# A change to a kernel

A Trainium2 kernel in Tile for eight cores. Each change is traced through the code before it is run; then its result is given, and at the end why.

## The reference

~~~python
import numpy as np
import jax
import jax.numpy as jnp
def _softmax(x, axis=-1):
    return jax.nn.softmax(x, axis=axis)
def _gelu(x):
    return jax.nn.gelu(x, approximate=True)
def _silu(x):
    return jax.nn.silu(x)
def _sigmoid(x):
    return jax.nn.sigmoid(x)
def _layernorm(x, axis=-1, eps=1e-05):
    m = jnp.mean(x, axis=axis, keepdims=True)
    v = jnp.var(x, axis=axis, keepdims=True)
    return (x - m) / jnp.sqrt(v + eps)
def _scatter_add(tgt, idx, src, axis=0):
    return tgt.at[idx].add(src)
def _segment_sum(src, seg, n):
    return jax.ops.segment_sum(src, seg, n)
kernel_name = 'mk_flamingo_gated_d1_seqx_r4_1dc17b'
def setup_float32(seed: int=0):
    np.random.seed(seed)
    _w = jnp.asarray
    def _rec_inputs():
        import jax
        import jax.numpy as jnp
        _rk = jax.random.key(0)
        x = -0.0002928 + 1 * jax.random.normal(jax.random.fold_in(_rk, 1), (4, 1024, 256), jnp.float32)
        _lenS = 1024 - jax.random.randint(jax.random.fold_in(_rk, 7), (4,), 0, max(1, 1024 // 4) + 1, jnp.int32)
        _lenS2 = 77 - jax.random.randint(jax.random.fold_in(_rk, 8), (4,), 0, max(1, 77 // 4) + 1, jnp.int32)
        _ctx_1024P = jax.random.normal(jax.random.fold_in(_rk, 11), (4, 16, 256), jnp.float32)
        _ctx_1024c = jax.random.dirichlet(jax.random.fold_in(_rk, 511), 0.3 * jnp.ones((16,), jnp.float32), (4, 77))
        _ctx_1024t = jnp.einsum('bsk,bkd->bsd', _ctx_1024c, _ctx_1024P)
        _ctx_1024t = _ctx_1024t * jax.lax.rsqrt(jnp.mean(jnp.square(_ctx_1024t)) + 1e-12) * 0.953939
        ctx_1024 = -1.39393e-06 + 0.999914 * (_ctx_1024t + 0.3 * jax.random.normal(jax.random.fold_in(_rk, 611), (4, 77, 256), jnp.float32))
        _g = jax.random.normal(jax.random.fold_in(_rk, 9001), (2, 1), jnp.float32)
        _g = jnp.sign(_g) * jnp.maximum(jnp.abs(_g), 1.0) + (_g == 0) * 1.0
        g_xattn = _g[0]
        g_ffn = _g[1]
        return (x, ctx_1024, g_xattn, g_ffn)
    x, ctx_1024, g_xattn, g_ffn = _rec_inputs()
    def _L0_xattn_setup():
        import jax, jax.numpy as jnp
        import numpy as np
        import math
        HEADS = 16
        D_MODEL = 256
        D_K = D_MODEL // HEADS
        key = jax.random.key(0)
        ks = jax.random.split(key, 11)
        B, S = (2, 512)
        s = 1.0 / math.sqrt(D_MODEL)
        return {'q': jax.random.normal(ks[0], (B, S, D_MODEL), jnp.float32), 'k': jax.random.normal(ks[1], (B, S, D_MODEL), jnp.float32), 'v': jax.random.normal(ks[2], (B, S, D_MODEL), jnp.float32), 'Wq': jax.random.normal(ks[3], (D_MODEL, D_MODEL), jnp.float32) * s, 'bq': jax.random.normal(ks[4], (D_MODEL,), jnp.float32) * s, 'Wk': jax.random.normal(ks[5], (D_MODEL, D_MODEL), jnp.float32) * s, 'bk': jax.random.normal(ks[6], (D_MODEL,), jnp.float32) * s, 'Wv': jax.random.normal(ks[7], (D_MODEL, D_MODEL), jnp.float32) * s, 'bv': jax.random.normal(ks[8], (D_MODEL,), jnp.float32) * s, 'Wo': jax.random.normal(ks[9], (D_MODEL, D_MODEL), jnp.float32) * s, 'bo': jax.random.normal(ks[10], (D_MODEL,), jnp.float32) * s}
    _L0_xattn_all = _L0_xattn_setup()
    _L0_xattn_in = {k: v for k, v in _L0_xattn_all.items() if k in ('Wq', 'bq', 'Wk', 'bk', 'Wv', 'bv', 'Wo', 'bo')}
    del _L0_xattn_all
    def _L0_ffn_setup():
        import jax, jax.numpy as jnp
        import numpy as np
        EMBED_DIM = 256
        HIDDEN_DIM = 1024
        NUM_EXPERTS = 8
        TOP_K = 2
        key = jax.random.key(0)
        ks = jax.random.split(key, 4)
        std1 = float(np.sqrt(2.0 / EMBED_DIM))
        std2 = float(np.sqrt(2.0 / HIDDEN_DIM))
        x = jax.random.normal(ks[0], (1, 512, EMBED_DIM), dtype=jnp.float32)
        w_router = jax.random.normal(ks[1], (EMBED_DIM, NUM_EXPERTS), dtype=jnp.float32) * 0.02
        w1 = jax.random.normal(ks[2], (NUM_EXPERTS, EMBED_DIM, HIDDEN_DIM), dtype=jnp.float32) * std1
        b1 = jnp.zeros((NUM_EXPERTS, HIDDEN_DIM), dtype=jnp.float32)
        w2 = jax.random.normal(ks[3], (NUM_EXPERTS, HIDDEN_DIM, EMBED_DIM), dtype=jnp.float32) * std2
        b2 = jnp.zeros((NUM_EXPERTS, EMBED_DIM), dtype=jnp.float32)
        return {'x': x, 'w_router': w_router, 'w1': w1, 'b1': b1, 'w2': w2, 'b2': b2}
    _L0_ffn_all = _L0_ffn_setup()
    _L0_ffn_in = {k: v for k, v in _L0_ffn_all.items() if k in ('w_router', 'w1', 'b1', 'w2', 'b2')}
    del _L0_ffn_all
    return {'x': x, 'ctx_1024': ctx_1024, 'g_xattn': g_xattn, 'g_ffn': g_ffn, 'L0_xattn_Wq': _L0_xattn_in['Wq'], 'L0_xattn_bq': _L0_xattn_in['bq'], 'L0_xattn_Wk': _L0_xattn_in['Wk'], 'L0_xattn_bk': _L0_xattn_in['bk'], 'L0_xattn_Wv': _L0_xattn_in['Wv'], 'L0_xattn_bv': _L0_xattn_in['bv'], 'L0_xattn_Wo': _L0_xattn_in['Wo'], 'L0_xattn_bo': _L0_xattn_in['bo'], 'L0_ffn_w_router': _L0_ffn_in['w_router'], 'L0_ffn_w1': _L0_ffn_in['w1'], 'L0_ffn_b1': _L0_ffn_in['b1'], 'L0_ffn_w2': _L0_ffn_in['w2'], 'L0_ffn_b2': _L0_ffn_in['b2']}
def reference_float32(x, ctx_1024, g_xattn, g_ffn, L0_xattn_Wq, L0_xattn_bq, L0_xattn_Wk, L0_xattn_bk, L0_xattn_Wv, L0_xattn_bv, L0_xattn_Wo, L0_xattn_bo, L0_ffn_w_router, L0_ffn_w1, L0_ffn_b1, L0_ffn_w2, L0_ffn_b2):
    import jax
    import jax.numpy as jnp
    def _L0_xattn_ref(q, k, v, Wq, bq, Wk, bk, Wv, bv, Wo, bo):
        import jax, jax.numpy as jnp
        import numpy as np
        import math
        HEADS = 16
        D_MODEL = 256
        D_K = D_MODEL // HEADS
        B, S, _ = q.shape
        def proj(x, W, b):
            y = x @ W.T + b
            return y.reshape(B, -1, HEADS, D_K).transpose(0, 2, 1, 3)
        qh, kh, vh = (proj(q, Wq, bq), proj(k, Wk, bk), proj(v, Wv, bv))
        scores = jnp.abs(jnp.einsum('bhsd,bhtd->bhst', qh, kh) / math.sqrt(D_K))
        attn = jax.nn.softmax(scores, axis=-1)
        out = jnp.einsum('bhst,bhtd->bhsd', attn, vh)
        concat = out.transpose(0, 2, 1, 3).reshape(B, S, D_MODEL)
        return concat @ Wo.T + bo
    def _L0_ffn_ref(x, w_router, w1, b1, w2, b2):
        import jax, jax.numpy as jnp
        import numpy as np
        EMBED_DIM = 256
        HIDDEN_DIM = 1024
        NUM_EXPERTS = 8
        TOP_K = 2
        orig_shape = x.shape
        xf = x.reshape(-1, EMBED_DIM)
        logits = xf @ w_router
        probs = jax.nn.softmax(logits, axis=-1)
        topk_w, topk_idx = jax.lax.top_k(probs, TOP_K)
        mask = jax.nn.one_hot(topk_idx, NUM_EXPERTS, dtype=xf.dtype)
        weights = jnp.sum(topk_w[..., None] * mask, axis=1)
        h = jnp.einsum('te,ieh->tih', xf, w1) + b1
        h = jax.nn.gelu(h)
        out = jnp.einsum('tih,ihe->tie', h, w2) + b2
        out = jnp.sum(out * weights[..., None], axis=1)
        return out.reshape(orig_shape)
    x = x + jnp.tanh(g_xattn[0]) * _L0_xattn_ref(_layernorm(x, axis=-1), ctx_1024, ctx_1024, L0_xattn_Wq, L0_xattn_bq, L0_xattn_Wk, L0_xattn_bk, L0_xattn_Wv, L0_xattn_bv, L0_xattn_Wo, L0_xattn_bo)
    x = x + jnp.tanh(g_ffn[0]) * _L0_ffn_ref(_layernorm(x, axis=-1), L0_ffn_w_router, L0_ffn_w1, L0_ffn_b1, L0_ffn_w2, L0_ffn_b2)
    return x
_drawn_inputs = setup_float32
def setup_float32(seed=0):
    import zlib
    import numpy as np
    out = dict(_drawn_inputs(seed))
    spreads = {'L0_ffn_b1': (0.0, 0.376), 'L0_ffn_b2': (0.0, 0.384)}
    factors = {}
    for name, (base, spread) in spreads.items():
        noise = np.random.default_rng([zlib.crc32(name.encode()), seed]).standard_normal(out[name].shape)
        drawn = base * np.exp(spread * noise) if base else spread * noise
        out[name] = jnp.asarray(drawn.astype(out[name].dtype))
    for name, factor in factors.items():
        out[name] = (out[name] * factor).astype(out[name].dtype)
    return out
def setup_inputs():
    return {k: jnp.asarray(v).astype(jnp.bfloat16) for k, v in setup_float32(0).items()}
def reference(**inputs):
    out = reference_float32(**{k: v.astype(jnp.float32) for k, v in inputs.items()})
    return jax.tree.map(lambda v: v.astype(jnp.bfloat16), out)
~~~

## The kernel

This version passes the check below.

~~~python
import numpy as np
import ml_dtypes
from concourse import mybir, bass
from concourse.libnrt import PhysicalAddress, get_dma_mask_from_physical, logical_to_physical_core_id
F32 = mybir.dt.float32
BF = mybir.dt.bfloat16
I32 = mybir.dt.int32
U32 = mybir.dt.uint32
AF = mybir.ActivationFunctionType
ALU = mybir.AluOpType
AX = mybir.AxisListType
NG = 2
TT = 2
G = 256
CAP = 256
R = 5
def input_shard_spec():
    return {
        "x": (("core_a", "core_b"), "hbm", None),
        "ctx_1024": (("core_a", "core_b"), None, None),
    }
def _consts():
    ident = np.eye(128, dtype=np.float32)
    iota1 = np.tile(np.arange(1, 257, dtype=np.float32), (128, 1))
    tri = np.triu(np.ones((128, 128), np.float32), 1)
    ones = np.ones((128, 128), np.float32)
    mk = (np.arange(128)[:, None] // 16 == np.arange(8)[None, :]).astype(np.float32)
    r = np.arange(640)
    head = np.where(r < 616, r // 77, -1)
    mv = (head[:, None] == np.arange(128)[None, :] // 16).astype(np.float32)
    md = (head[:, None] == np.arange(8)[None, :]).astype(np.float32)
    mvo = np.concatenate([mv, md], 1).reshape(5, 128, 136).transpose(1, 0, 2).reshape(128, 680)
    i8 = np.tile(np.arange(8, dtype=np.float32), (128, 1))
    rest = np.concatenate([iota1, tri, ones, mvo, i8], 1)
    return np.concatenate([ident, mk], 1).astype(ml_dtypes.bfloat16), rest.astype(ml_dtypes.bfloat16)
def kernel(tc, ins, outs):
    nc = tc.nc
    V = nc.vector
    S = nc.scalar
    T = nc.tensor
    PL = nc.gpsimd
    out = outs[0]
    ET = mybir.EngineType
    id_np, rest_np = _consts()
    id_d = nc.inline_tensor(id_np, "k_ident")
    rest_d = nc.inline_tensor(rest_np, "k_rest")
    CW = rest_np.shape[1]
    with (
        tc.sbuf_pool(name="sb", bufs=1) as sb,
        tc.sbuf_pool(name="rot", bufs=2) as rot,
        tc.sbuf_pool(name="rot3", bufs=4) as rot3,
        tc.sbuf_pool(name="fb", bufs=1) as fb,
        tc.psum_pool(name="ps", bufs=1) as ps,
        tc.manual_schedule(engines={ET.PE, ET.Activation, ET.DVE}),
    ):
        banks = [ps.tile([128, 512], F32, name=f"bk{i}") for i in range(8)]
        use = {"list": list(range(8)), "i": 0}
        def phase(lst):
            use["list"], use["i"] = lst, 0
        def view(b, shape, dt):
            n = int(np.prod(shape[1:]))
            ap = banks[b][:] if dt == F32 else banks[b][:].bitcast(dt)
            ap = ap[:, 0:n]
            return ap.rearrange("p (a b) -> p a b", a=shape[1]) if len(shape) == 3 else ap
        def pb(shape, dt):
            b = use["list"][use["i"] % len(use["list"])]
            use["i"] += 1
            return view(b, shape, dt)
        zb = sb.tile([128, 512], BF, name="zb")
        V.memset(zb[:], 0.0)
        mhalf = sb.tile([128, TT], F32, name="mhalf")
        V.memset(mhalf[:], -0.5)
        def busy(n):
            for _ in range(n):
                T.matmul(banks[7][:], lhsT=zb[:, 0:128], rhs=zb[:], start=True, stop=True)
        busy(7)
        x_sb = sb.tile([128, 4, 256], BF, name="x_sb")
        xv = ins["x"][:, :, :].flatten().rearrange("(p t f) -> p t f", p=128, t=4)
        wnat = {}
        for nm in ("Wk", "Wq", "Wv", "Wo"):
            wnat[nm] = sb.tile([128, 2, 256], BF, name=f"{nm}_nat")
        def ldw(nm, eng):
            eng.dma_start(out=wnat[nm][:], in_=ins[f"L0_xattn_{nm}"][:, :].rearrange("(a p) f -> p a f", p=128))
        brow = sb.tile([8, 128], BF, name="brow")
        brow_src = {}
        def ldb(i, eng):
            nm = ("bq", "bk", "bv", "bo")[i]
            eng.dma_start(out=brow[2 * i : 2 * i + 2, :], in_=ins[f"L0_xattn_{nm}"][:].rearrange("(a p) -> a p", a=2))
        c1_sb = sb.tile([128, 136], BF, name="c1_sb")
        ctx_sb = sb.tile([77, 256], BF, name="ctx_sb")
        c_sb = sb.tile([128, CW], BF, name="c_sb")
        g_b = sb.tile([128, 2], BF, name="g_b")
        bo_b = sb.tile([128, 256], BF, name="bo_b")
        wr = sb.tile([128, 2, 8], BF, name="wr")
        nc.scalar.dma_start(out=c1_sb[:], in_=id_d[:, :])
        nc.sync.dma_start(out=x_sb[:, 0:2, :], in_=xv[:, 0:2, :])
        ldb(1, PL)
        nc.scalar.dma_start(out=ctx_sb[:], in_=ins["ctx_1024"][0, :, :])
        ldw("Wk", nc.sync)
        ldb(0, PL)
        ldw("Wq", nc.sync)
        ldb(2, PL)
        ldb(3, PL)
        nc.sync.dma_start(out=x_sb[:, 2:4, :], in_=xv[:, 2:4, :])
        ldw("Wv", nc.sync)
        nc.sync.dma_start(out=c_sb[:], in_=rest_d[:, :])
        PL.dma_start(out=g_b[:, 0:1], in_=ins["g_xattn"][:].partition_broadcast(128))
        PL.dma_start(out=g_b[:, 1:2], in_=ins["g_ffn"][:].partition_broadcast(128))
        ldw("Wo", nc.sync)
        nc.sync.dma_start(out=wr[:], in_=ins["L0_ffn_w_router"][:, :].rearrange("(a p) f -> p a f", p=128))
        nc.sync.dma_start(out=bo_b[:], in_=ins["L0_xattn_bo"][:].partition_broadcast(128))
        warm = sb.tile([128, 2], F32, name="warm")
        S.activation(warm[:], zb[:, 0:2], AF.Exp)
        ident = c1_sb[:, 0:128]
        mk = c1_sb[:, 128:136]
        kblk = sb.tile([128, 2, 640], BF, name="kblk")
        ctxr = sb.tile([128, 2, 640], BF, name="ctxr")
        b1p = sb.tile([128, 1024], BF, name="b1p")
        b2p = sb.tile([128, 256], BF, name="b2p")
        PL.memset(ctxr[:, :, 616:640], 0.0)
        PL.memset(kblk[:, :, 616:640], 0.0)
        PL.memset(b1p[:], 0.0)
        PL.memset(b2p[:], 0.0)
        nc.sync.dma_start(out=b1p[0:8, :], in_=ins["L0_ffn_b1"][:, :])
        nc.sync.dma_start(out=b2p[0:8, :], in_=ins["L0_ffn_b2"][:, :])
        w1a = sb.tile([128, 8, 2, 1024], BF, name="w1a")
        w2a = sb.tile([128, 8, 8, 256], BF, name="w2a")
        w1 = [w1a[:, e] for e in range(8)]
        w2 = [w2a[:, e] for e in range(8)]
        for e in range(8):
            nc.sync.dma_start(out=w1[e], in_=ins["L0_ffn_w1"][e, :, :].rearrange("(a p) f -> p a f", p=128))
            nc.sync.dma_start(out=w2[e], in_=ins["L0_ffn_w2"][e, :, :].rearrange("(a p) f -> p a f", p=128))
        o = 0
        iota1 = c_sb[:, o : o + 256]; o += 256
        tri = c_sb[:, o : o + 128]; o += 128
        ones = c_sb[:, o : o + 128]; o += 128
        mvo = c_sb[:, o : o + 680].rearrange("p (r f) -> p r f", r=5); o += 680
        iota8 = c_sb[:, o : o + 8]; o += 8
        xg = [sb.tile([128, 2, CAP], BF, name=f"xg{i}") for i in range(2)]
        hT = [sb.tile([128, 8, CAP], BF, name=f"hT{i}") for i in range(2)]
        oTa = sb.tile([128, 8 * NG, 2, CAP], BF, name="oTa")
        oT = [oTa[:, i] for i in range(8 * NG)]
        every = sb.tile([128, 8, 1024], BF, name="every")
        def fills():
            for i in range(0, 8 * NG, 2):
                PL.memset(oTa[:, i : i + 2].rearrange("p i f c -> p (i f c)").bitcast(F32), 0.0)
        wT = {nm: sb.tile([128, 2, 256], BF, name=f"{nm}T") for nm in ("Wk", "Wv", "Wq", "Wo")}
        def wtrans(nm, eng=None):
            pt = pb([128, 2, 256], BF)
            for k in range(2):
                for a in range(2):
                    T.transpose(pt[:, k, a * 128 : (a + 1) * 128], wnat[nm][:, a, k * 128 : (k + 1) * 128], ident)
            (V.tensor_copy if eng is V else S.copy)(wT[nm][:], pt[:])
        x1 = sb.tile([128, 4, 256], F32, name="x1")
        xp = sb.tile([128, 4, 256], F32, name="xp")
        xn2b = sb.tile([128, 4, 256], BF, name="xn2b")
        P = sb.tile([128, 4, 8, CAP], BF, name="P")
        fin = sb.tile([128, 4, 256], BF, name="fin")
        cnt = sb.tile([1, NG, 9], I32, name="cnt")
        okc = sb.tile([1, NG], I32, name="okc")
        shift = sb.tile([128, 1], F32, name="shift")
        V.memset(shift[:], -64.0)
        st = {}
        gl = sb.tile([128, 1], BF, name="gl")
        gf = sb.tile([128, 2], F32, name="gf")
        tgx = gf[:, 0:1]
        tgf = gf[:, 1:2]
        bf32 = sb.tile([128, 8], F32, name="bf32")
        bcol = sb.tile([128, 8], BF, name="bcol")
        vo = sb.tile([128, 2, R, 136], BF, name="vo")
        def prep_g1():
            V.tensor_scalar(gf[:], g_b[:], 40.0, None, ALU.min)
            S.activation(gf[:], gf[:], AF.Exp, scale=2.0)
        def prep_g2():
            V.tensor_scalar(gf[:], gf[:], 1.0, None, ALU.add)
            V.reciprocal(gf[:], gf[:])
            V.tensor_scalar(gf[:], gf[:], -2.0, 1.0, ALU.mult, ALU.add)
        kept = {}
        def per_group(g, shape, dt, name):
            if (g, name) not in kept:
                kept[g, name] = sb.tile(shape, dt, name=f"{name}{g}")
            return kept[g, name]
        def rstd_pool(var, tag, g):
            y = per_group(g, [128, TT], F32, f"y{tag}")
            V.tensor_scalar(y[:], var, 1e-5, None, ALU.add)
            PL.tensor_tensor(y[:], y[:], mhalf[:], ALU.pow)
            return y
        def prep_ctx():
            pt = pb([128, 2, 128], BF)
            for k in range(2):
                T.transpose(pt[:, k, 0:77], ctx_sb[:, k * 128 : (k + 1) * 128], ident[0:77, 0:77])
            for k in range(2):
                V.tensor_copy(
                    ctxr[:, k, 0:616].rearrange("p (h t) -> p h t", h=8),
                    pt[:, k, 0:77].unsqueeze(1).to_broadcast([128, 8, 77]),
                )
        def prep_bias():
            pt = pb([128, 8], BF)
            T.transpose(pt[:], brow[:], ident[0:8, 0:8])
            S.copy(bf32[:], pt[:])
            S.copy(bcol[:], pt[:])
        def prep_k():
            kps = pb([128, 2, 128], F32)
            for a in range(2):
                for k in range(2):
                    T.matmul(kps[:, a, 0:77], lhsT=wT["Wk"][:, k, a * 128 : (a + 1) * 128], rhs=ctxr[:, k, 0:77], start=(k == 0), stop=(k == 1))
            st["kps"] = kps
        def prep_kb(a):
            V.scalar_tensor_tensor(
                kblk[:, a, 0:616].rearrange("p (h t) -> p h t", h=8),
                st["kps"][:, a, 0:77].unsqueeze(1).to_broadcast([128, 8, 77]),
                bf32[:, 2 + a : 3 + a],
                mk.unsqueeze(2).to_broadcast([128, 8, 77]),
                ALU.add, ALU.mult,
            )
        def prep_v_mm(a):
            for p, (r0, rn) in enumerate(((0, 4), (4, 1))):
                vps = pb([128, 4, 128], F32)
                for r in range(r0, r0 + rn):
                    for k in range(2):
                        T.matmul(vps[:, r - r0, :], lhsT=ctxr[:, k, r * 128 : (r + 1) * 128], rhs=wT["Wv"][:, k, a * 128 : (a + 1) * 128], start=(k == 0), stop=(k == 1))
                st["vps", a, p] = vps
        def prep_v_ev(a):
            for p, (r0, rn) in enumerate(((0, 4), (4, 1))):
                V.tensor_tensor(vo[:, a, r0 : r0 + rn, 0:128], st["vps", a, p][:, 0:rn, :], mvo[:, r0 : r0 + rn, 0:128], ALU.mult)
        b1c = sb.tile([128, 8, 8], F32, name="b1c")
        def prep_b1():
            pt = pb([128, 8, 128], BF)
            for m in range(8):
                T.transpose(pt[:, m, :], b1p[:, m * 128 : (m + 1) * 128], ident)
            S.copy(b1c[:], pt[:, :, 0:8])
        def prep_c():
            cps = pb([128, 256], F32)
            for k in range(2):
                T.matmul(cps[:], lhsT=bcol[:, 4 + k : 5 + k].to_broadcast([128, 128]), rhs=wT["Wo"][:, k, :], start=(k == 0), stop=(k == 1))
            crow = sb.tile([128, 256], F32, name="crow")
            V.tensor_tensor(crow[:], cps[:], bo_b[:], ALU.add)
            PL.tensor_scalar(crow[:], crow[:], tgx, None, ALU.mult)
            for t in range(4):
                PL.tensor_tensor(xp[:, t, :], crow[:], x_sb[:, t, :], ALU.add)
        worh = sb.tile([128, 2, 8], BF, name="worh")
        worl = sb.tile([128, 2, 8], BF, name="worl")
        swr = sb.tile([128, 8], F32, name="swr")
        cwr = sb.tile([128, 8], F32, name="cwr")
        def prep_r1():
            rps = pb([128, 4, 8], F32)
            for j in range(2):
                for k in range(2):
                    T.matmul(rps[:, j, :], lhsT=wnat["Wo"][:, k, j * 128 : (j + 1) * 128], rhs=wr[:, k, :], start=(k == 0), stop=(k == 1))
            worf = sb.tile([128, 2, 8], F32, name="worf")
            V.tensor_scalar(worf[:], rps[:, 0:2, :], tgx, None, ALU.mult)
            V.tensor_copy(worh[:], worf[:])
            V.tensor_tensor(worl[:], worf[:], worh[:], ALU.subtract)
        def prep_r2():
            rps2 = pb([128, 3, 8], F32)
            for k in range(2):
                T.matmul(rps2[:, 0, :], lhsT=ones, rhs=wr[:, k, :], start=(k == 0), stop=(k == 1))
            for k in range(2):
                T.matmul(rps2[:, 1, :], lhsT=bcol[:, 6 + k : 7 + k].to_broadcast([128, 128]), rhs=wr[:, k, :], start=(k == 0), stop=(k == 1))
            for k in range(2):
                for i, w in enumerate((worh, worl)):
                    T.matmul(rps2[:, 2, :], lhsT=bcol[:, 4 + k : 5 + k].to_broadcast([128, 128]), rhs=w[:, k, :], start=(k == 0 and i == 0), stop=(k == 1 and i == 1))
            cw0 = sb.tile([128, 8], F32, name="cw0")
            V.tensor_copy(swr[:], rps2[:, 0, :])
            V.tensor_copy(cw0[:], rps2[:, 1, :])
            V.scalar_tensor_tensor(cwr[:], cw0[:], tgx, rps2[:, 2, :], ALU.mult, ALU.add)
        def a_ln(g):
            t0 = g * TT
            stt = rot.tile([128, TT, 6], F32, name="st")
            mv = rot.tile([128, TT, 2], F32, name="mv")
            for t in range(TT):
                V.bn_stats(stt[:, t, :], x_sb[:, t0 + t, :])
            for t in range(TT):
                V.bn_aggr(mv[:, t, :], stt[:, t, :])
            st["mv", g] = mv
            st["rs", g] = rstd_pool(mv[:, :, 1], "a", g)
        def a_xn(g):
            t0 = g * TT
            mv, rs = st["mv", g], st["rs", g]
            xn = rot.tile([128, TT, 256], BF, name="xn")
            for t in range(TT):
                V.tensor_scalar(xn[:, t, :], x_sb[:, t0 + t, :], mv[:, t, 0:1], rs[:, t : t + 1], ALU.subtract, ALU.mult)
            st["xn", g] = xn
        def a_xnT(g):
            xn = st["xn", g]
            xnT = rot.tile([128, 2, G], BF, name="xnT")
            pt = pb([128, 2, G], BF)
            for t in range(TT):
                for k in range(2):
                    T.transpose(pt[:, k, t * 128 : (t + 1) * 128], xn[:, t, k * 128 : (k + 1) * 128], ident)
            V.tensor_copy(xnT[:], pt[:])
            st["xnT", g] = xnT
        def a_q(g):
            xnT = st["xnT", g]
            qps = pb([128, 2, G], F32)
            for a in range(2):
                for k in range(2):
                    T.matmul(qps[:, a, :], lhsT=wT["Wq"][:, k, a * 128 : (a + 1) * 128], rhs=xnT[:, k, :], start=(k == 0), stop=(k == 1))
            st["qps", g] = qps
            st["qT", g] = rot.tile([128, 2, G], BF, name="qT")
            st["E", g] = rot.tile([128, 10, G], BF, name="E")
        def a_qe(g, a, eng):
            if eng is V:
                V.tensor_scalar(st["qT", g][:, a, :], st["qps", g][:, a, :], bf32[:, a : a + 1], None, ALU.add)
            else:
                S.activation(st["qT", g][:, a, :], st["qps", g][:, a, :], AF.Identity, bias=bf32[:, a : a + 1])
        def a_s(g, j):
            qT = st["qT", g]
            sp = pb([128, 2, G], F32)
            for i in range(2):
                a, r = divmod(2 * j + i, 5)
                T.matmul(sp[:, i, :], lhsT=kblk[:, a, r * 128 : (r + 1) * 128], rhs=qT[:, a, :], start=True, stop=True)
            st["sp", g, j] = sp
        def a_abs(g, j, eng):
            ab = rot3.tile([128, 2, G], F32, name="ab")
            sp = st["sp", g, j]
            if eng is S:
                S.activation(ab[:], sp[:], AF.Abs)
            else:
                V.tensor_scalar(ab[:].bitcast(I32), sp[:].bitcast(I32), 0x7FFFFFFF, None, ALU.bitwise_and)
            st["ab", g, j] = ab
        def a_exp(g, j):
            S.activation(st["E", g][:, 2 * j : 2 * j + 2, :], st["ab", g, j][:], AF.Exp, scale=0.25, bias=shift[:])
        def a_xT(g, eng):
            t0 = g * TT
            xT = rot.tile([128, 2, G], BF, name="xT")
            pt = pb([128, 2, G], BF)
            for k in range(2):
                for t in range(TT):
                    T.transpose(pt[:, k, t * 128 : (t + 1) * 128], x_sb[:, t0 + t, k * 128 : (k + 1) * 128], ident)
            (V.tensor_copy if eng is V else S.copy)(xT[:], pt[:])
            st["xT", g] = xT
        def a_av(g, t):
            E = st["E", g]
            av = pb([128, 2, 136], F32)
            for a in range(2):
                for r in range(R):
                    T.matmul(av[:, a, :], lhsT=E[:, a * 5 + r, t * 128 : (t + 1) * 128], rhs=vo[:, a, r, :], start=(r == 0), stop=(r == 4))
            st["av", g, t] = av
            if t == 0:
                st["at", g] = rot.tile([128, TT, 256], BF, name="at")
        def a_norm(g, t):
            av = st["av", g, t]
            if t == 0:
                st["rd", g] = rot.tile([128, TT, 2, 8], F32, name="rd")
            rd = st["rd", g][:, t]
            V.reciprocal(rd, av[:, :, 128:136])
            V.tensor_tensor(
                st["at", g][:, t, :].rearrange("p (a h d) -> p a h d", a=2, h=8),
                av[:, :, 0:128].rearrange("p a (h d) -> p a h d", h=8),
                rd.unsqueeze(3).to_broadcast([128, 2, 8, 16]),
                ALU.mult,
            )
        def a_ok(g):
            fl = per_group(g, [128, TT * 16], BF, "fl")
            V.tensor_scalar(fl[:], st["rd", g][:].rearrange("p t a h -> p (t a h)"), 1e-30, 0.0, ALU.is_ge, ALU.is_equal)
            st["fl", g] = fl
        def a_atT(g, eng):
            at = st["at", g]
            atT = per_group(g, [128, 2, G], BF, "atT")
            pt = pb([128, 2, G], BF)
            for t in range(TT):
                for k in range(2):
                    T.transpose(pt[:, k, t * 128 : (t + 1) * 128], at[:, t, k * 128 : (k + 1) * 128], ident)
            (V.tensor_copy if eng is V else S.copy)(atT[:], pt[:])
            st["atT", g] = atT
        def a_o(g):
            xT, atT = st["xT", g], st["atT", g]
            op = pb([128, TT, 256], F32)
            for t in range(TT):
                for k in range(2):
                    T.matmul(op[:, t, :], lhsT=atT[:, k, t * 128 : (t + 1) * 128], rhs=wT["Wo"][:, k, :], start=(k == 0), stop=(k == 1))
            st["op", g] = op
            lp = pb([128, TT, 8], F32)
            for t in range(TT):
                ts = slice(t * 128, (t + 1) * 128)
                mm = [(xT, wr), (atT, worh), (atT, worl)]
                for i, (l_, r_) in enumerate(mm):
                    for k in range(2):
                        T.matmul(lp[:, t, :], lhsT=l_[:, k, ts], rhs=r_[:, k, :], start=(i == 0 and k == 0), stop=(i == 2 and k == 1))
            st["lp", g] = lp
        def a_x1(g):
            t0 = g * TT
            V.scalar_tensor_tensor(x1[:, t0 : t0 + TT, :], st["op", g][:], tgx, xp[:, t0 : t0 + TT, :], ALU.mult, ALU.add)
        def a_u(g):
            u = per_group(g, [128, TT, 8], F32, "u")
            V.tensor_tensor(u[:], st["lp", g][:], cwr[:].unsqueeze(1).to_broadcast([128, TT, 8]), ALU.add)
            st["u", g] = u
        def a_ln2(g):
            t0 = g * TT
            st2 = per_group(g, [128, TT, 6], F32, "st2")
            mv2 = per_group(g, [128, TT, 2], F32, "mv2")
            for t in range(TT):
                V.bn_stats(st2[:, t, :], x1[:, t0 + t, :])
            for t in range(TT):
                V.bn_aggr(mv2[:, t, :], st2[:, t, :])
            st["mv2", g] = mv2
            st["rs2", g] = rstd_pool(mv2[:, :, 1], "b", g)
            nm2 = per_group(g, [128, TT], F32, "nm2")
            V.tensor_scalar(nm2[:], mv2[:, :, 0], -1.0, None, ALU.mult)
            st["nm2", g] = nm2
        def a_top2(g):
            u, nm2 = st["u", g], st["nm2", g]
            m8 = per_group(g, [128, TT, 8], F32, "m8")
            i8 = per_group(g, [128, TT, 8], U32, "i8")
            for t in range(TT):
                V.scalar_tensor_tensor(u[:, t, :], swr[:], nm2[:, t : t + 1], u[:, t, :], ALU.mult, ALU.add)
            for t in range(TT):
                V.max(m8[:, t, :], u[:, t, :])
            for t in range(TT):
                V.max_index(i8[:, t, :], m8[:, t, :], u[:, t, :])
            mask = per_group(g, [128, TT, 8], BF, "mask")
            m12 = per_group(g, [128, TT, 2, 8], BF, "m12")
            V.tensor_tensor(m12[:], iota8.unsqueeze(1).unsqueeze(1).to_broadcast([128, TT, 2, 8]), i8[:, :, 0:2].unsqueeze(3).to_broadcast([128, TT, 2, 8]), ALU.is_equal)
            V.tensor_tensor(mask[:], m12[:, :, 0, :], m12[:, :, 1, :], ALU.add)
            st["m12", g] = m12
            st["m8", g] = m8
            st["mask", g] = mask
        def a_pos_mm(g):
            pp = pb([128, 3, 8], F32)
            m12 = st["m12", g]
            for w, terms in ((0, ((ones, 0), (ones, 1))), (2, ((ones, 0), (tri, 1))), (1, ((tri, 0),))):
                mm = [(l_, m12[:, t, c, :]) for l_, t in terms for c in range(2)]
                for i, (l_, r_) in enumerate(mm):
                    T.matmul(pp[:, w, :], lhsT=l_, rhs=r_, start=(i == 0), stop=(i == len(mm) - 1))
            st["pp", g] = pp
        def a_nmr(g):
            nmr = per_group(g, [128, TT], F32, "nmr")
            V.tensor_tensor(nmr[:], st["nm2", g][:], st["rs2", g][:], ALU.mult)
            st["nmr", g] = nmr
        def a_xn2(g, t, eng):
            t0 = g * TT
            mv2, rs2 = st["mv2", g], st["rs2", g]
            if eng is S:
                S.activation(xn2b[:, t0 + t, :], x1[:, t0 + t, :], AF.Identity, bias=st["nmr", g][:, t : t + 1], scale=rs2[:, t : t + 1])
            else:
                V.tensor_scalar(xn2b[:, t0 + t, :], x1[:, t0 + t, :], mv2[:, t, 0:1], rs2[:, t : t + 1], ALU.subtract, ALU.mult)
        def a_pos(g):
            pp = st["pp", g]
            V.tensor_scalar(cnt[0:1, g, 0:8], pp[0:1, 0, :], 1.0, None, ALU.max)
            V.tensor_reduce(cnt[0:1, g, 8:9], pp[0:1, 0, :], AX.X, ALU.max)
            pos = per_group(g, [128, TT, 8], F32, "pos")
            V.scalar_tensor_tensor(pos[:], pp[:, 1:3, :], 1.0, st["mask", g][:], ALU.add, ALU.mult)
            st["pos", g] = pos
        big = sb.tile([1, NG, 8], U32, name="big")
        def a_big(g):
            c8 = per_group(g, [1, 8], F32, "c8")
            V.max(c8[:], st["pp", g][0:1, 0, :])
            V.max_index(big[0:1, g, :], c8[:], st["pp", g][0:1, 0, :])
        def a_d(g):
            d = per_group(g, [128, TT, 8], F32, "d")
            for t in range(TT):
                V.tensor_scalar(d[:, t, :], st["u", g][:, t, :], st["m8", g][:, t, 0:1], st["rs2", g][:, t : t + 1], ALU.subtract, ALU.mult)
            th = per_group(g, [128, TT, 8], F32, "th")
            S.activation(th[:], d[:], AF.Tanh, scale=0.5)
            st["th", g] = th
        def a_gate(g):
            th = st["th", g]
            ea = per_group(g, [128, TT, 8], F32, "ea")
            eb = per_group(g, [128, TT, 8], F32, "eb")
            V.tensor_scalar(eb[:], th[:], -1.0, 1.0, ALU.mult, ALU.add)
            V.reciprocal(eb[:], eb[:])
            V.scalar_tensor_tensor(ea[:], th[:], 1.0, eb[:], ALU.add, ALU.mult)
            sm = per_group(g, [128, TT], F32, "sm")
            V.tensor_reduce(sm[:], ea[:], AX.X, ALU.add)
            V.reciprocal(sm[:], sm[:])
            V.tensor_scalar(sm[:], sm[:], tgf, None, ALU.mult)
            gate = per_group(g, [128, TT, 8], BF, "gate")
            for t in range(TT):
                V.scalar_tensor_tensor(gate[:, t, :], ea[:, t, :], sm[:, t : t + 1], st["mask", g][:, t, :], ALU.mult, ALU.mult)
            st["gate", g] = gate
        vsr = [V.shape_register(e) for e in range(16)]
        def a_P(g, e):
            t0 = g * TT
            vr = vsr[8 * g + e]
            for t in range(TT):
                if 8 * g + e == 0:
                    V.tensor_scalar(P[:, t0 + t, e, :], iota1, st["pos", g][:, t, e : e + 1], None, ALU.is_equal)
                    continue
                V.tensor_scalar(P[:, t0 + t, e, :].shape_from_register(vr), iota1.shape_from_register(vr), st["pos", g][:, t, e : e + 1], None, ALU.is_equal)
        xps = view(5, [128, 2, CAP], F32)
        ops = view(6, [128, 2, CAP], F32)
        yps = view(7, [128, TT, 256], F32)
        hb = {"i": 0}
        psr = [T.shape_register(e) for e in range(16)]
        zsr = [T.shape_register(16 + e) for e in range(16)]
        asr = [S.shape_register(e) for e in range(16)]
        asr1 = [S.shape_register(16 + e) for e in range(16)]
        def a_true(g):
            qT = st["qT", g]
            ab = fb.tile([128, 8, 77], F32, name="fab")
            mx = fb.tile([128, 8], F32, name="fmx")
            Eb = fb.tile([128, 640], BF, name="fE")
            EbT = fb.tile([128, R, 128], BF, name="fET")
            rf = fb.tile([128, 8], F32, name="frd")
            V.memset(Eb[:, 616:640], 0.0)
            for t in range(TT):
                for a in range(2):
                    for c in range(2):
                        sp = view(3 + c, [128, 308], F32)
                        T.matmul(sp, lhsT=qT[:, a, t * 128 : (t + 1) * 128], rhs=kblk[:, a, c * 308 : c * 308 + 308], start=True, stop=True)
                        S.activation(ab[:, 4 * c : 4 * c + 4, :], sp.rearrange("p (h t) -> p h t", h=4), AF.Abs)
                    V.tensor_reduce(mx[:], ab[:], AX.X, ALU.max)
                    V.tensor_tensor(ab[:], ab[:], mx[:].unsqueeze(2).to_broadcast([128, 8, 77]), ALU.subtract)
                    S.activation(Eb[:, 0:616].rearrange("p (h t) -> p h t", h=8), ab[:], AF.Exp, scale=0.25)
                    pt = view(5, [128, R, 128], BF)
                    for r in range(R):
                        T.transpose(pt[:, r, :], Eb[:, r * 128 : (r + 1) * 128], ident)
                    V.tensor_copy(EbT[:], pt)
                    av = view(6, [128, 136], F32)
                    for r in range(R):
                        T.matmul(av[:, :], lhsT=EbT[:, r, :], rhs=vo[:, a, r, :], start=(r == 0), stop=(r == R - 1))
                    V.reciprocal(rf[:], av[:, 128:136])
                    V.tensor_tensor(
                        st["at", g][:, t, a * 128 : (a + 1) * 128].rearrange("p (h d) -> p h d", h=8),
                        av[:, 0:128].rearrange("p (h d) -> p h d", h=8),
                        rf[:].unsqueeze(2).to_broadcast([128, 8, 16]),
                        ALU.mult,
                    )
            pt = view(5, [128, 2, G], BF)
            for t in range(TT):
                for k in range(2):
                    T.transpose(pt[:, k, t * 128 : (t + 1) * 128], st["at", g][:, t, k * 128 : (k + 1) * 128], ident)
            V.tensor_copy(st["atT", g][:], pt)
        def a_ok_mm(g):
            okp = pb([128, TT * 16], F32)
            T.matmul(okp[0:1, :], lhsT=ones[:, 0:1], rhs=st["fl", g][:], start=True, stop=True)
            V.tensor_reduce(okc[0:1, g : g + 1], okp[0:1, :], AX.X, ALU.max)
        def a_guard(g):
            bad = nc.values_load(okc[0:1, g : g + 1], engines=(ET.PE, ET.Activation, ET.DVE), min_val=0, max_val=128, skip_runtime_bounds_check_because="counts 0/1 flags of 128 partitions")
            with tc.If(bad > 0):
                a_true(g)
                if g == 1:
                    S.activation(gl[:], zb[:, 0:1], AF.Gelu_apprx_tanh)
        why = "counts are clamped to >= 1 or >= 128 and, like the 0/1 flags, are sums over at most 256"
        def shapes_v(vs, g):
            for q in range(2):
                V.move_shape(vsr[8 * g + 4 * q : 8 * g + 4 * q + 4], [[(1, vs[4 * q + i]), (1, 1), (1, 1), (1, 1)] for i in range(4)])
        def shapes_pa(vs, g):
            for q in range(2):
                r = slice(8 * g + 4 * q, 8 * g + 4 * q + 4)
                T.move_shape(psr[r], [[(1, vs[4 * q + i]), (1, 1), (1, 1), (1, 1)] for i in range(4)])
                T.move_shape(zsr[r], [[(0, vs[4 * q + i]), (1, 1), (1, 1), (1, 1)] for i in range(4)])
                S.move_shape(asr1[r], [[(1, vs[4 * q + i]), (1, 1), (1, 1), (1, 1)] for i in range(4)])
                S.move_shape(asr[r], [[(1, vs[4 * q + i]), (CAP, 2), (1, 1), (1, 1)] for i in range(4)])
        def load(ap, engines, lo):
            return nc.values_load_multi_w_load_instructions(ap, engines=engines, min_val=lo, max_val=CAP, skip_runtime_bounds_check_because=why)[1]
        def counts(g):
            vs = load(cnt[0:1, g, :], (ET.PE, ET.Activation, ET.DVE), 1)
            st["most", g] = vs[8]
            shapes_v(vs[:8], g)
            shapes_pa(vs[:8], g)
        def m_over(g):
            es = nc.values_load_multi_w_load_instructions(big[0:1, g, 0:3], engines=(ET.PE,), min_val=0, max_val=7, skip_runtime_bounds_check_because="indices into 8 counts")[1]
            t0 = g * TT
            Sw = [fb.tile([128, 256], BF, name=f"Sw{j}") for j in range(3)]
            gw = fb.tile([128, 3], F32, name="gw")
            Ow = [fb.tile([128, 256], BF, name=f"Ow{j}") for j in range(3)]
            bk = [view((3, 4, 5)[j], [128, 512], F32) for j in range(3)]
            for j in range(3):
                e1 = bass.ds(es[j], 1)
                sv, ots = bk[j][:, 0:128].bitcast(BF), bk[j][:, 256:384].bitcast(BF)
                for t in range(TT):
                    T.transpose(sv[:, t * 128 : (t + 1) * 128], P[:, t0 + t, e1, 128:256].rearrange("p a b -> p (a b)"), ident)
                for t in range(TT):
                    T.matmul(bk[j][:, 128:129], lhsT=P[:, t0 + t, e1, 128:256].rearrange("p a b -> p (a b)"), rhs=st["gate", g][:, t, e1], start=(t == 0), stop=(t == TT - 1))
                for f in range(2):
                    T.transpose(ots[:, f * 128 : (f + 1) * 128], oTa[:, bass.ds(es[j] + 8 * g, 1), f, 128:256].rearrange("p a b -> p (a b)"), ident)
            for j in range(3):
                sv, ots = bk[j][:, 0:128].bitcast(BF), bk[j][:, 256:384].bitcast(BF)
                V.tensor_copy(gw[:, j : j + 1], bk[j][:, 128:129])
                V.tensor_copy(Sw[j][:], sv)
                V.tensor_scalar(Ow[j][:], ots, gw[:, j : j + 1], None, ALU.mult)
            for j in range(3):
                for t in range(TT):
                    T.matmul(yps[:, t, :], lhsT=Sw[j][:, t * 128 : (t + 1) * 128], rhs=Ow[j][:], start=False, stop=False, skip_group_check=True)
        def rare(g):
            with tc.If(st["most", g] > 128):
                m_over(g)
        def m_gather(i):
            g, e = divmod(i, 8)
            t0 = g * TT
            pr, ar = psr[i], asr[i]
            for k in range(2):
                for t in range(TT):
                    T.matmul(xps[:, k, :].shape_from_register(pr), lhsT=xn2b[:, t0 + t, k * 128 : (k + 1) * 128], rhs=P[:, t0 + t, e, :].shape_from_register(pr), start=(t == 0), stop=(t == TT - 1))
            S.activation(xg[i % 2][:].shape_from_register(ar), xps[:].shape_from_register(ar), AF.Identity)
        def m_w1(i):
            g, e = divmod(i, 8)
            b = i % 2
            pr, ar = psr[i], asr[i]
            for m2_ in range(4):
                hl = (3, 4) if i < 6 else (3, 4, 0)
                hp = view(hl[hb["i"] % len(hl)], [128, 2, CAP], F32)
                hb["i"] += 1
                on_act = m2_ % 2 == 1
                for mi in range(2):
                    m = m2_ * 2 + mi
                    if not on_act:
                        T.matmul(hp[:, mi, :].shape_from_register(pr), lhsT=b1p[:, m * 128 : (m + 1) * 128], rhs=ident[:, e : e + 1].to_broadcast([128, CAP]).shape_from_register(zsr[i]), start=True, stop=False)
                    for k in range(2):
                        T.matmul(hp[:, mi, :].shape_from_register(pr), lhsT=w1[e][:, k, m * 128 : (m + 1) * 128], rhs=xg[b][:, k, :].shape_from_register(pr), start=(on_act and k == 0), stop=(k == 1))
                if on_act:
                    for mi in range(2):
                        m = m2_ * 2 + mi
                        S.activation(hT[b][:, m, :].shape_from_register(asr1[i]), hp[:, mi, :].shape_from_register(asr1[i]), AF.Gelu_apprx_tanh, bias=b1c[:, m, e : e + 1])
                    continue
                S.activation(hT[b][:, 2 * m2_ : 2 * m2_ + 2, :].shape_from_register(ar), hp[:].shape_from_register(ar), AF.Gelu_apprx_tanh)
        def m_w2(i):
            g, e = divmod(i, 8)
            b = i % 2
            pr, ar = psr[i], asr[i]
            for f in range(2):
                T.matmul(ops[:, f, :].shape_from_register(pr), lhsT=b2p[:, f * 128 : (f + 1) * 128], rhs=ident[:, e : e + 1].to_broadcast([128, CAP]).shape_from_register(zsr[i]), start=True, stop=False)
                for m in range(8):
                    T.matmul(ops[:, f, :].shape_from_register(pr), lhsT=w2[e][:, m, f * 128 : (f + 1) * 128], rhs=hT[b][:, m, :].shape_from_register(pr), start=False, stop=(m == 7))
            S.activation(oT[i].shape_from_register(ar), ops[:].shape_from_register(ar), AF.Identity)
        def m_S(i):
            g, e = divmod(i, 8)
            t0 = g * TT
            sps = view(2, [128, 512], F32)
            sv = sps[:, 0:128].bitcast(BF)
            for t in range(TT):
                T.transpose(sv[:, t * 128 : (t + 1) * 128], P[:, t0 + t, e, 0:128], ident)
            for t in range(TT):
                T.matmul(sps[:, 128:129], lhsT=P[:, t0 + t, e, 0:128], rhs=st["gate", g][:, t, e : e + 1], start=(t == 0), stop=(t == TT - 1))
            Sm = rot3.tile([128, 256], BF, name="Sm")
            gs = rot3.tile([128, 1], F32, name="gs")
            V.tensor_copy(Sm[:], sv)
            V.tensor_copy(gs[:], sps[:, 128:129])
            st["S", i] = Sm
            st["gs", i] = gs
        def m_oT(i):
            ots = (view(2, [128, 512], F32)[:, 256:384] if i < 5 else view(1, [128, 512], F32)[:, 0:128]).bitcast(BF)
            for f in range(2):
                T.transpose(ots[:, f * 128 : (f + 1) * 128], oT[i][:, f, 0:128], ident)
            O = rot.tile([128, 256], BF, name="O")
            V.tensor_scalar(O[:], ots[:], st["gs", i][:], None, ALU.mult)
            st["O", i] = O
        def m_scatter(i):
            e = i % 8
            if e == 0:
                T.matmul(yps[:].rearrange("p a b -> p (a b)"), lhsT=ident, rhs=zb[:], start=True, stop=False, skip_group_check=True)
            for t in range(TT):
                T.matmul(yps[:, t, :], lhsT=st["S", i][:, t * 128 : (t + 1) * 128], rhs=st["O", i][:], start=False, stop=(e == 7), skip_group_check=True)
        def m_fin(g):
            t0 = g * TT
            V.tensor_tensor(fin[:, t0 : t0 + TT, :], yps[:], x1[:, t0 : t0 + TT, :], ALU.add)
        a_ln(0)
        prep_ctx()
        prep_bias()
        wtrans("Wk")
        wtrans("Wq")
        busy(2)
        a_xn(0)
        prep_k()
        prep_g1()
        prep_kb(0)
        a_xnT(0)
        busy(2)
        a_ln(1)
        for t in range(2 * TT):
            PL.memset(P[:, t].rearrange("p e c -> p (e c)").bitcast(F32), 0.0)
        a_q(0)
        a_qe(0, 0, V)
        a_qe(0, 1, S)
        busy(2)
        prep_kb(1)
        a_s(0, 0)
        a_s(0, 1)
        wtrans("Wv")
        a_abs(0, 0, S)
        a_exp(0, 0)
        a_abs(0, 1, V)
        a_s(0, 2)
        a_s(0, 3)
        a_exp(0, 1)
        a_abs(0, 2, V)
        a_s(0, 4)
        prep_v_mm(0)
        for a in range(2):
            PL.tensor_copy(vo[:, a, :, 128:136], mvo[:, :, 128:136])
        a_abs(0, 3, V)
        a_exp(0, 2)
        prep_v_ev(0)
        a_xn(1)
        a_exp(0, 3)
        a_abs(0, 4, S)
        prep_v_mm(1)
        prep_v_ev(1)
        a_exp(0, 4)
        a_xnT(1)
        wtrans("Wo", V)
        busy(3)
        a_q(1)
        a_av(0, 0)
        prep_g2()
        a_norm(0, 0)
        a_av(0, 1)
        a_qe(1, 1, S)
        a_qe(1, 0, S)
        a_norm(0, 1)
        prep_c()
        prep_r1()
        a_xT(0, V)
        phase([0, 1, 2])
        phase([7])
        a_ok(0)
        a_ok_mm(0)
        phase([0, 1, 2])
        a_s(1, 0)
        a_abs(1, 0, V)
        a_s(1, 1)
        a_abs(1, 1, S)
        phase([3, 4, 5, 6])
        a_atT(0, V)
        a_exp(1, 0)
        phase([0, 1, 2])
        a_s(1, 2)
        phase([5, 6])
        prep_r2()
        phase([3, 4])
        a_guard(0)
        a_o(0)
        a_abs(1, 2, S)
        a_exp(1, 1)
        a_x1(0)
        a_u(0)
        phase([0, 1, 2])
        prep_b1()
        a_s(1, 3)
        a_s(1, 4)
        a_abs(1, 3, S)
        a_exp(1, 2)
        phase([5, 6])
        a_xT(1, S)
        busy(3)
        a_ln2(0)
        a_abs(1, 4, S)
        a_exp(1, 3)
        a_exp(1, 4)
        S.activation(gl[:], st["E", 1][:, 9, 0:1], AF.Gelu_apprx_tanh)
        a_top2(0)
        phase([3, 4])
        a_pos_mm(0)
        busy(3)
        a_nmr(0)
        a_xn2(0, 0, V)
        a_pos(0)
        a_P(0, 0)
        a_xn2(0, 1, V)
        counts(0)
        a_P(0, 1)
        a_P(0, 2)
        phase([0, 1])
        fills()
        for r in range(8):
            PL.memset(every[:, r, :].bitcast(F32), 0.0)
        ov = out[:, :, :].flatten().rearrange("(r p f) -> p r f", r=8, p=128)
        recvs = []
        with tc.collective(replica_groups=[list(range(8))], shared_outs=[every[:]], sems=2) as cc:
            def send(g):
                cols = slice(g * 512, g * 512 + 512)
                for arm in tc.SwitchCoreId([ET.Pool], n=256):
                    rank = arm.logical % 8
                    root = logical_to_physical_core_id(arm.logical - rank, arm.node_id_4 & 1, trn_type="TRN2")
                    pa = PhysicalAddress.from_phys(root)
                    if rank == 0:
                        cc.wait_entry_barrier(synchronizes=[every[:, :, cols]])
                        cc.wait_inc(cc.sems[g], sum(recv_counts(arm)), acquire=[every[:, :, cols]])
                    else:
                        cc.remote_dma(
                            every[:, rank, cols], fin[:, 2 * g : 2 * g + 2, :].rearrange("p t f -> p (t f)"),
                            remote_sem=cc.sems[g], pid=pa.pnc, routing_id=pa.rid,
                            dma_engine_mask=get_dma_mask_from_physical(arm.pa.phys, root),
                        )
            def recv_counts(arm):
                base = arm.logical - arm.logical % 8
                ph = [logical_to_physical_core_id(base + r, arm.node_id_4 & 1, trn_type="TRN2") for r in range(8)]
                return [bin(get_dma_mask_from_physical(p, ph[0])).count("1") for p in ph[1:]]
            def store(g):
                cols = slice(g * 512, g * 512 + 512)
                nc.sync.dma_start(out=ov[:, 1:8, cols], in_=every[:, 1:8, cols])
                nc.sync.dma_start(out=ov[:, 0, cols], in_=fin[:, 2 * g : 2 * g + 2, :].rearrange("p t f -> p (t f)"))
            N = 8 * NG
            m_gather(0)
            a_big(0)
            a_d(0)
            a_gate(0)
            for i in range(N + 2):
                if i < N:
                    m_w1(i)
                    m_S(i)
                    if i + 3 < N:
                        a_P((i + 3) // 8, (i + 3) % 8)
                if i + 1 < N:
                    m_gather(i + 1)
                if i > 1:
                    if (i - 2) % 8 == 7:
                        rare((i - 2) // 8)
                    m_oT(i - 2)
                if 0 < i <= N:
                    m_w2(i - 1)
                if i > 1:
                    m_scatter(i - 2)
                    if (i - 2) % 8 == 7:
                        m_fin((i - 2) // 8)
                        send((i - 2) // 8)
                if i == 0:
                    a_av(1, 0)
                    a_av(1, 1)
                    a_norm(1, 0)
                    a_norm(1, 1)
                    a_ok(1)
                    a_ok_mm(1)
                if i == 1:
                    a_atT(1, V)
                    a_guard(1)
                if i == 2:
                    a_o(1)
                    a_x1(1)
                    a_u(1)
                    a_ln2(1)
                if i == 3:
                    a_top2(1)
                    a_nmr(1)
                if i == 4:
                    a_pos_mm(1)
                    a_pos(1)
                    a_xn2(1, 0, V)
                    a_xn2(1, 1, V)
                    counts(1)
                    a_big(1)
                    a_d(1)
                if i == 5:
                    a_gate(1)
            for g in range(NG):
                store(g)
~~~

## The check

Each version is built for the chip and then run in the instruction-level simulator with its race detector on. The run must end, and the outputs must be finite and agree with the reference within bounds. A version can fail by a data race, a semaphore race, a deadlock, NaN or inf, wrong values, a read of memory that it has not written, or a refusal by the build. The simulator fills memory that was never written with NaN and refuses most reads of bytes that still belong to an earlier tile. Tile gives a tile its slot at its first write; tiles of one tag take their slots in the order in which the code first writes them, while other ready work may be reordered; a deadlock over slots is found when the kernel is built.

## Change 1, to the kernel above

~~~diff
--- before.py
+++ after.py
@@ -646,6 +646,7 @@
         def m_fin(g):
             t0 = g * TT
             V.tensor_tensor(fin[:, t0 : t0 + TT, :], yps[:], x1[:, t0 : t0 + TT, :], ALU.add)
+        phase([0, 1, 2, 3, 4, 5, 6])
         a_ln(0)
         prep_ctx()
         prep_bias()
@@ -657,87 +658,93 @@
         prep_g1()
         prep_kb(0)
         a_xnT(0)
-        busy(2)
+        a_xT(0, S)
         a_ln(1)
         for t in range(2 * TT):
             PL.memset(P[:, t].rearrange("p e c -> p (e c)").bitcast(F32), 0.0)
+        a_xT(1, S)
         a_q(0)
         a_qe(0, 0, V)
         a_qe(0, 1, S)
         busy(2)
         prep_kb(1)
+        phase([3, 4, 5, 6, 0, 1, 2, 7])
         a_s(0, 0)
         a_s(0, 1)
+        a_abs(0, 0, S)
+        a_abs(0, 1, V)
+        a_exp(0, 0)
         wtrans("Wv")
-        a_abs(0, 0, S)
-        a_exp(0, 0)
-        a_abs(0, 1, V)
         a_s(0, 2)
         a_s(0, 3)
+        a_s(0, 4)
         a_exp(0, 1)
         a_abs(0, 2, V)
-        a_s(0, 4)
         prep_v_mm(0)
         for a in range(2):
             PL.tensor_copy(vo[:, a, :, 128:136], mvo[:, :, 128:136])
         a_abs(0, 3, V)
         a_exp(0, 2)
+        a_abs(0, 4, V)
+        a_exp(0, 3)
         prep_v_ev(0)
-        a_xn(1)
-        a_exp(0, 3)
-        a_abs(0, 4, S)
         prep_v_mm(1)
         prep_v_ev(1)
         a_exp(0, 4)
-        a_xnT(1)
-        wtrans("Wo", V)
+        phase([0])
+        wtrans("Wo")
         busy(3)
-        a_q(1)
+        a_xn(1)
+        phase([5, 6])
         a_av(0, 0)
         prep_g2()
+        phase([3])
+        a_xnT(1)
+        phase([6])
+        a_av(0, 1)
         a_norm(0, 0)
-        a_av(0, 1)
+        phase([4])
+        a_q(1)
+        a_qe(1, 0, S)
         a_qe(1, 1, S)
-        a_qe(1, 0, S)
-        a_norm(0, 1)
+        phase([2, 7])
         prep_c()
         prep_r1()
-        a_xT(0, V)
-        phase([0, 1, 2])
-        phase([7])
+        a_norm(0, 1)
         a_ok(0)
-        a_ok_mm(0)
         phase([0, 1, 2])
         a_s(1, 0)
-        a_abs(1, 0, V)
-        a_s(1, 1)
-        a_abs(1, 1, S)
         phase([3, 4, 5, 6])
         a_atT(0, V)
+        phase([7])
+        a_ok_mm(0)
+        phase([1])
+        a_s(1, 1)
+        a_abs(1, 0, S)
         a_exp(1, 0)
-        phase([0, 1, 2])
-        a_s(1, 2)
         phase([5, 6])
         prep_r2()
+        phase([2])
+        a_s(1, 2)
         phase([3, 4])
         a_guard(0)
         a_o(0)
-        a_abs(1, 2, S)
+        a_abs(1, 1, S)
         a_exp(1, 1)
         a_x1(0)
         a_u(0)
         phase([0, 1, 2])
+        a_s(1, 3)
+        a_abs(1, 2, S)
+        a_exp(1, 2)
+        a_s(1, 4)
+        phase([5])
         prep_b1()
-        a_s(1, 3)
-        a_s(1, 4)
-        a_abs(1, 3, S)
-        a_exp(1, 2)
-        phase([5, 6])
-        a_xT(1, S)
         busy(3)
         a_ln2(0)
+        a_abs(1, 3, S)
+        a_exp(1, 3)
         a_abs(1, 4, S)
-        a_exp(1, 3)
         a_exp(1, 4)
         S.activation(gl[:], st["E", 1][:, 9, 0:1], AF.Gelu_apprx_tanh)
         a_top2(0)
~~~

### Trace

1. The diff, hunk by hunk.
- `phase([0, 1, 2, 3, 4, 5, 6])` is added before `a_ln(0)`, so early `pb` calls rotate over banks 0-6.
- One `busy(2)` (bank 7) is removed. `a_xT(0, S)` and `a_xT(1, S)` move up, touching tag `xT` in `rot` (2 slots), `x_sb`, and two banks.
- `phase([3, 4, 5, 6, 0, 1, 2, 7])` precedes the group 0 scores. Their abs, exp and `prep_v` calls are reordered, and `a_abs(0, 4)` goes from S to V.
- `wtrans("Wo")` moves from V to S under `phase([0])`. `a_xn(1)`, `a_xnT(1)`, `a_av(0, *)`, `a_q(1)`, `prep_c` and `prep_r1` are interleaved with explicit phases.
- Group 1 scores, `a_atT(0)`, `a_ok_mm(0)`, `prep_r2` and `prep_b1` get a new order, and scores (1,2), (1,3), (1,4) and `prep_b1` also new banks. `a_abs(1, 0)` goes from V to S.

2. Call inventory. Scores (0,0..4) and (1,0..4) each appear once, as do their abs and exp. All four `wtrans`, both `a_xT`, both halves of `prep_v`, `prep_c`, `prep_r1`, `prep_r2` and `prep_b1` remain. Only two dummy `busy` matmuls are lost, and nothing reads their product.

3. First stretch of banks, list 0-6, index 0. `prep_ctx` takes 0 (V copies it), `prep_bias` 1 (S copies), Wk 2, Wq 3, `prep_k` 4, `a_xnT(0)` 5, `a_xT(0)` 6. The index then wraps: `a_xT(1)` takes 0 and `a_q(0)` takes 1. Question: does the wrap overwrite anything unread? Bank 0 was read by the two `V.tensor_copy` into `ctxr`, and bank 1 by `S.copy(bf32...)` and `S.copy(bcol...)`, all earlier in the code. `kps` on bank 4 must live until `prep_kb(1)`. No call between takes 4, and `busy` uses 7. Closed.

4. Second list, 3,4,5,6,0,1,2,7.
- `a_s(0,0)` takes 3 and `a_s(0,1)` takes 4. `prep_kb(1)` stands directly above the `phase`, so `kps` has been read.
- Wv takes 5, `a_s(0,2)` 6, `a_s(0,3)` 0, `a_s(0,4)` 1. `qps` of group 0 on bank 1 was read by both `a_qe`.
- `prep_v_mm(0)` takes 2 and 7. Eight calls are now spent.
- `prep_v_mm(1)` takes 3 and 4, whose scores were read by `a_abs(0,0,S)` and `a_abs(0,1,V)`.
- Scores on 6, 0 and 1 are read by `a_abs(0,2..4, V)` before anything returns there.

5. Explicit phases through the first group's output.
- Wo on 0: score (0,3) was read by its abs.
- `busy(3)` on 7: that bank holds `st["vps", 0, 1]`, which `prep_v_ev(0)` has read.
- `a_av(0,0)` on 5: Wv was copied out by S.
- `a_xnT(1)` on 3: `st["vps", 1, 0]` was read by `prep_v_ev(1)`.
- `a_av(0,1)` on 6: score (0,2) is done. `a_norm(0,0)` then reads 5.
- `a_q(1)` on 4: `st["vps", 1, 1]` is done. Both `a_qe(1, *, S)` follow at once.
- `prep_c` on 2 and `prep_r1` on 7: `st["vps", 0, 0]` and the dummy product are dead. `a_norm(0,1)` still finds `av` on 6, since no call in between takes 6.

6. Group 1 scores.
- `a_s(1,0)` on 0: Wo was copied.
- `a_atT(0)` on 3: `a_xnT(1)` was evacuated.
- `a_ok_mm(0)` on 7: `rps` was read into `worf`.
- `a_s(1,1)` on 1: score (0,4) was read long before.
- `prep_r2` on 5: `av(0,0)` was normalised.
- `a_s(1,2)` on 2: `cps` was read into `crow`.
- `a_o(0)` takes 3 and 4, read by `a_x1(0)` and `a_u(0)`.
- `a_s(1,3)` on 0 comes after `a_abs(1, 0, S)`. `a_s(1,4)` on 1 comes after `a_abs(1, 1, S)`. This is the tightest reuse, and both readers are above the writers.
- `prep_b1` on 5: eight 128-column bf16 blocks are 2048 bytes, one bank; `rps2` was read.
- `a_abs(1,3)` and `a_abs(1,4)` still find 0 and 1, because `busy(3)` only uses 7, whose `okp` was reduced to `okc`.

7. The conditional body. `a_true(0)` writes `view(3 + c, ...)`, `view(5, ...)` and `view(6, ...)`. Are scores (1,1) and (1,2), live across `a_guard(0)`, exposed? They sit on 1 and 2. On 3 `atT` was copied, on 4 `qps` of group 1 was read by both `a_qe`, on 5 `rps2` was read by `swr`, `cw0` and `cwr`, and on 6 `av(0,1)` was normalised. `a_o(0)` reads `atT` after the block, as it must. Closed.

8. Slots. `ab` has four in `rot3`. The fifth first write, `a_abs(0, 4, V)`, needs `a_exp(0, 0)`, which is earlier. The sixth, `a_abs(1,0)`, needs `a_exp(0,1)`; the ninth and tenth, `a_abs(1,3)` and `a_abs(1,4)`, need `a_exp(0,4)` and `a_exp(1,0)`, all above them. `xT`, `xn`, `xnT`, `qT`, `E`, `at` and `rd` have two slots for two groups and never recycle. The PE, ACT and DVE streams follow code order, and each wait found points upward in the code, so no cycle forms.

9. Operands ready under their names.
- `a_xT(1, S)` reads `x_sb[:, 2:4]`, loaded by an earlier DMA on `nc.sync`.
- `a_av(0,0)` needs all five `a_exp(0, *)`, `prep_v_ev(0)`, `prep_v_ev(1)` and the Pool copies into `vo[..., 128:136]`, all above.
- `prep_c` and `prep_r1` read `tgx` after `prep_g2`, and `prep_c` reads `wT["Wo"]` after its copy.
- `a_ok(0)` reads both halves of `rd` after `a_norm(0,1)`.
- `prep_r2` reads `worh` and `worl` from `prep_r1`.

10. Engines and PSUM. S copying a bf16 transpose to SBUF and V masking 32-bit words of PSUM into fp32 `ab` are legal: the Trainium skill's PSUM page lets both engines read PSUM at any dtype and forbids two engines on one bank × quadrant at once. Do new neighbours collide? Every new access goes through the `banks` tiles, where Tile orders cross-engine pairs on one bank. TensorE follows itself in program order, which that skill page also gives for matmul writes. Every group closes with `stop` before its bank is reused, and each begins with `start`, so stale bits do not enter a sum.

11. Entry to the main loop. `pp` is on 3 as before, read by `a_pos(0)` and `a_big(0)` before `m_w1(0)`. `xps` on 5 follows the `b1c` copy; `m_S` on 2 follows `a_abs(1,2)`; `a_av(1,0)` and `a_av(1,1)` take 0 and 1 after `a_abs(1,3)` and `a_abs(1,4)`. No new tile is added, so space is unchanged.

12. Forecast: no fault was found. The riskiest new access is `a_s(1, 4)` writing bank 1 soon after score (1,1); `a_abs(1, 1, S)`, placed before `a_x1(0)`, closes it. The change reorders work and reassigns banks with each reader ahead of the next writer, so a pass is expected.

Verdict before the run: it passes the check (chance of passing: 92 in 100).

### Result

The version passed the check.

## Why change 1 passed

A near version gave wrong values:

~~~text
AssertionError: relative error 1.003009e-01 > 2e-2
assert 0.10030094400070708 < 0.02
~~~

From that version to this one:

~~~diff
--- before.py
+++ after.py
@@ -719,5 +719,5 @@
         phase([7])
         a_ok_mm(0)
-        phase([0, 1, 2])
+        phase([1])
         a_s(1, 1)
         a_abs(1, 0, S)
@@ -725,5 +725,5 @@
         phase([5, 6])
         prep_r2()
-        phase([0, 1, 2])
+        phase([2])
         a_s(1, 2)
         phase([3, 4])
~~~

The easiest break is the bank of the group 1 scores. `phase` runs `use["list"], use["i"] = lst, 0`, so every call restarts at the head of its list. `a_s(1, 0)` takes bank 0. This version writes `phase([1])` before `a_s(1, 1)` and `phase([2])` before `a_s(1, 2)`, so scores (1,0), (1,1) and (1,2) go to banks 0, 1 and 2, and each stays there until its own abs has read it; at most two are unread at once, since `a_abs(1, 0, S)` stands before `a_s(1, 2)`. `a_s(1, 3)` returns to 0 after `a_abs(1, 0, S)`, and `a_s(1, 4)` to 1 after `a_abs(1, 1, S)`.

The near version writes `phase([0, 1, 2])` at both places. By the code, `a_s(1, 1)` then overwrites bank 0 before `a_abs(1, 0, S)`; `a_s(1, 2)` overwrites it before `a_abs(1, 1, S)`; `a_s(1, 3)` does so before `a_abs(1, 2, S)`. Three of the five abs tiles of group 1 therefore hold the next pair's scores. These same-bank accesses stay in code order, TensorE's own writes by its queue and the pairs across engines by Tile, so no race is reported and the result is finite: the message gives only a relative error of 0.1003 against 2e-2. The message names no bank; this cause follows from the code. The deciding rule comes from the code: a PSUM view must be read before `pb` hands out its bank again.

On a chip. No chip run of this version is shown, and a pass in the simulator leaves that open.

The trace in hindsight. The forecast was right. Step 6 decided it: it places `a_s(1,0)`, `a_s(1,1)` and `a_s(1,2)` on 0, 1 and 2, and finds `a_abs(1, 0, S)` and `a_abs(1, 1, S)` above the writers that return to 0 and 1. Steps 3 to 5 recount correctly: the first list wraps after seven calls, the second is spent after eight. In step 8, the fifth `ab` waits on `a_exp(0, 0)` and the tenth on `a_exp(1,0)`, as stated.

Step 12 picks `a_s(1, 4)` as the riskiest access; the near version's fault is at `a_s(1, 1)`, `a_s(1, 2)` and `a_s(1, 3)`, whose banks step 6 also covers. The pass settles the slot order and, on the paths that the run took, the bank reuse in the simulator; nothing printed shows whether the body of `a_guard(0)` in step 7 ran.

To carry over. When a reorder delays the readers of PSUM views taken from a hand-rotated bank list, write out the bank of each call, counting every reset of the list, and check that each view is read before its bank is handed out again. Tile's ordering makes an early reuse silent wrong data, not a race.
